# A change to a kernel

A Trainium2 kernel in raw Bass. Each change is traced through the code before it is run; then its result is given, and at the end why.

## The inputs

From the reference program:

~~~python
kernel_name = 'mk_flamingo_gated_d1_seqx_r8_60bf08'
~~~

The reference program's inputs, by name, type and shape:

~~~text
x: float32 [8, 128, 512]
ctx_4096: float32 [8, 128, 512]
g_xattn: float32 [1]
g_ffn: float32 [1]
L0_xattn_Wq: float32 [4096, 512]
L0_xattn_Wk: float32 [1024, 512]
L0_xattn_Wv: float32 [1024, 512]
L0_xattn_Wd: float32 [512, 4096]
L0_ffn_gate_q: int32 [1792, 512]
L0_ffn_gate_absmax: float32 [14336]
L0_ffn_up_q: int32 [1792, 512]
L0_ffn_up_absmax: float32 [14336]
L0_ffn_down_q: int32 [512, 1792]
L0_ffn_down_absmax: float32 [14336]
~~~

## The kernel

This version passes the check below. Parts that the changes do not touch are left out, as marked.

~~~python
from contextlib import ExitStack
import concourse.bass as bass
from concourse import mybir
ALU = mybir.AluOpType
ACT = mybir.ActivationFunctionType
F32 = mybir.dt.float32
F32R = mybir.dt.float32r
I32 = mybir.dt.int32
AX_X = mybir.AxisListType.X
P = 128
B, S, D = 8, 128, 512
TOK = B * S
HALF = TOK // 2
KT = D // P
NG, NE = 8, 4
M = 1792
MT = M // P
SCALE = float(P) ** -0.5
EPS = 1e-5
MASKED = -3.0e38
# ... lines 21 to 44 stand in the diff
    (10, 11): (0.0918029248714447, -0.029296472668647766),
    (12, 13): (0.12190712988376617, -0.16882582008838654),
# ... lines 47 to 49 left out
    (4, 5): (0.09966793656349182, 0.014562436379492283),
    (6, 7): (0.09105003625154495, 0.0),
# ... lines 52 to 69 stand in the diff
            return (on or stack).enter_context(nc.sbuf_tensor(name, shape, dt))
        def sem(name):
            return stack.enter_context(nc.semaphore(name))
        banks = [stack.enter_context(nc.psum_tensor(f"bank{i}", [P, D], F32)) for i in range(8)]
        proj_ps, s_ps, t_ps, o_ps, y_ps = banks[0:2], banks[2:4], banks[4], banks[5], banks[6:8]
# ... lines 75 to 88 left out
        line_at = sb("line_at", [P, 16])
        attn = ExitStack()
# ... lines 91 to 102 stand in the diff
        bias = [sb(f"bias{i}", [P, NE], F32, attn) for i in range(2)]
        rsum = [sb(f"rsum{i}", [P, NE], F32, attn) for i in range(2)]
        rinv = [sb(f"rinv{i}", [P, NE], F32, attn) for i in range(2)]
        q_raw = sb("q_raw", [P, CH], I32, attn)
        absmax = sb("absmax", [P, CH], F32, attn)
        q_c = [sb(f"q_c{i}", [P, CH], F32, attn) for i in range(2)]
# ... lines 109 to 112 left out
        pt_hi = sb("pt_hi", [P, NE, P], F32R, attn)
        pt_lo = sb("pt_lo", [P, NE, P], F32R, attn)
# ... lines 115 to 130 left out
        w_in = [sem(f"w_in{i}") for i in range(2)]
# ... lines 132 to 140 left out
        w_hi_done, w_split = sem("w_hi_done"), sem("w_split")
        proj_done, proj_hi, proj_split = sem("proj_done"), sem("proj_hi"), sem("proj_split")
# ... lines 143 to 145 left out
        o_done, ot_hi_done, ot_split = sem("o_done"), sem("ot_hi_done"), sem("ot_split")
        y_done, y_added = sem("y_done"), sem("y_added")
# ... lines 148 to 153 left out
        def f32(ap):
            return ap.bitcast(F32)
        def flat(tile):
            return tile[:, :, :].rearrange("p a b -> p (a b)")
        def flat4(tile):
            return tile[:, :, :, :].rearrange("p a k m -> p (a k m)")
        def h_cols(j, t=None):
            at, n = (j * TOK, TOK) if t is None else (j * TOK + t * HALF, HALF)
            return h[:, :, :].rearrange("p j t -> p (j t)")[:, bass.ds(at, n)]
        def wq(w, kt, e):
            at = e // 2 * W_QH + (kt * 2 + e % 2) * P
            return w[:, at:at + P]
# ... lines 166 to 197 stand in the diff
            if done:
                dve.wait_ge(y_added, (NG - 1) * B + b + 1)
# ... lines 200 to 202 left out
            dve.wait_ge(stats_done, done + b + 1)
            nc.vector.bn_aggr(mv[:, b, :], stats[:, b, :]).then_inc(mv_done, 1)
            dve.wait_ge(mv_done, done + b + 1)
            nc.vector.tensor_scalar(eps_var[:, b:b + 1], mv[:, b, 1:2], EPS, None, ALU.add).then_inc(eps_done, 1)
        def ln_power(pool, done, b):
            pool.wait_ge(eps_done, done + b + 1)
            nc.gpsimd.tensor_tensor(rstd[:, b:b + 1], eps_var[:, b:b + 1], minus_half[:, b:b + 1], ALU.pow).then_inc(rstd_done, 1)
        def ln_norm(dve, done, b):
            dve.wait_ge(rstd_done, done + b + 1)
            wait_past(dve, ln_turned, done + b - 1)
            nc.vector.tensor_scalar(xn[b % 2][:, :], xs[:, b, :], mv[:, b, 0:1], rstd[:, b:b + 1],
                                    ALU.subtract, ALU.mult).then_inc(xn_done, 1)
        def ln_turn(pe, done, b):
            pe.wait_ge(xn_done, done + b + 1)
            wait_past(pe, ln_split, done + b - 1)
            for k in range(KT):
                mm = nc.tensor.transpose(ln_bank(done, b)[:, k * P:(k + 1) * P], xn[b % 2][:, k * P:(k + 1) * P], ident[:, :])
            mm.then_inc(ln_turned, 1)
        def ln_high(act, done, b):
            act.wait_ge(ln_turned, done + b + 1)
            nc.scalar.activation(ln_hi[:, :, b * P:(b + 1) * P], ln_bank(done, b)[:, :].rearrange("p (k t) -> p k t", k=KT),
                                 ACT.Copy).then_inc(ln_hi_done, 1)
        def ln_low(dve, done, b):
            dve.wait_ge(ln_hi_done, done + b + 1)
            at = slice(b * P, (b + 1) * P)
            nc.vector.tensor_tensor(ln_lo[:, :, at], ln_bank(done, b)[:, :].rearrange("p (k t) -> p k t", k=KT),
                                    f32(ln_hi[:, :, at]), ALU.subtract).then_inc(ln_split, 1)
        block = stack.enter_context(nc.Block())
        @block.sync
        def _(sp):
# ... lines 233 to 236 left out
            for k in range(KT):
                sp.dma_start(ctx_raw[:, k, :], ctx_t[k * P:(k + 1) * P, :]).then_inc(ctx_in[k], 16)
            for b in range(4, B):
                load_x(b)
            sp.dma_start(gate_raw[:, :], gates.partition_broadcast(P)).then_inc(gates_in, 16)
            def load_q(c):
                wait_past(sp, qc_done, c)
                sp.dma_start(q_raw[:, :], ff_q[:, bass.ds(c * CH, CH)]).then_inc(q_in, 16)
            def load_absmax(c):
                for i in range(2):
                    sp.dma_start(absmax[64 * i:64 * (i + 1), :],
                                 ff_absmax[i, bass.ds(c * CH, CH)].partition_broadcast(64)).then_inc(absmax_in, 16)
            def store(c):
                sp.wait_ge(w_scaled, c + 1)
                sp.dma_start(ff_w[:, bass.ds(c * CH, CH)], w_out[:, :]).then_inc(w_stored, 16)
# ... lines 252 to 259 left out
            def load_gu(j, i, free):
                if free:
                    sp.wait_ge(gu_split, j - 1)
                sp.dma_start(gu_raw[i][:, :], ff_w[:, bass.ds(j * FF_J, 2 * D)]).then_inc(gu_in[i], 16)
            def load_dn(j, i, free):
# ... lines 265 to 271 stand in the diff
            for c in range(CHUNKS - 3, CHUNKS):
                store(c)
# ... lines 274 to 277 left out
            sp.wait_ge(w_stored, 16 * CHUNKS)
# ... lines 279 to 284 left out
            for b in range(B):
                sp.wait_ge(fin_done, b + 1)
                sp.dma_start(out[b], xs[:, b, :]).then_inc(out_done, 16)
# ... lines 288 to 307 stand in the diff
                                        ALU.mult).then_inc(norm_done, 1)
            def scale(c, i, ahead):
                pool.wait_ge(qc_done, c + (1 + ahead))
                pool.wait_ge(absmax_in, (c + 1) * 32)
                wait_past(pool, w_stored, c * 16)
                pool.wait_ge(env_done, c + 1)
                nc.gpsimd.tensor_tensor(w_out[:, :], line[i][8, 9][:, :], absmax[:, :], ALU.mult).then_inc(w_scaled, 1)
            def chunk(c, i):
                if isinstance(c, int) and c < 2:
                    pool.wait_ge(qc_done, c + 1)
                else:
                    scale(c - 2, i, 2)
# ... lines 320 to 346 stand in the diff
            pool.wait_ge(ident_zero, 1)
            nc.gpsimd.affine_select(out=ident[:, :], in_=ident[:, :], compare_op=ALU.not_equal, fill=1.0, base=0,
# ... lines 349 to 352 left out
            pool.wait_ge(half_set, 1)
# ... lines 354 to 380 stand in the diff
            with pool.Fori(0, MT // 2) as jj:
                for i in range(2):
# ... lines 383 to 402 stand in the diff
                    ins = nc.scalar.activation(prob[i][:, e, :], prob[i][:, e, :], ACT.Exp, bias=bias[i][:, e:e + 1],
                                               scale=SCALE, accum_out=rsum[i][:, e:e + 1])
                ins.then_inc(exp_done, 1)
            def pt_high(n):
                act.wait_ge(t_done, n + 1)
                nc.scalar.activation(flat(pt_hi), t_ps[:, :], ACT.Copy).then_inc(pt_hi_done, 1)
            def ot_high(n):
                act.wait_ge(o_done, n + 1)
                nc.scalar.activation(flat(ot_hi), o_ps[:, :], ACT.Copy).then_inc(ot_hi_done, 1)
            def chunk(c, i):
                act.wait_ge(qc_done, c + 1)
                wait_past(act, w_scaled, c - 1)
                for key in ACT_LINES:
# ... lines 416 to 442 stand in the diff
                ln_high(act, 0, b)
            first_piece(1)
            for b in range(2, 4):
                ln_high(act, 0, b)
            first_piece(2)
            for k in range(KT):
# ... lines 449 to 477 stand in the diff
                    wait_past(act, h_done, 2 * j + (t - 1))
                    nc.scalar.activation(silu[t][:, :], g_ps[i][t][:, :], ACT.Silu).then_inc(silu_done, 1)
            def down_parts(jj, i):
# ... lines 481 to 483 left out
                nc.scalar.activation(dn_hi[i][:, :], dn_raw[i][:, :], ACT.Copy).then_inc(dn_hi_done, 1)
                if isinstance(jj, int):
                    act.wait_ge(h_done, 2 * j + 2)
                nc.scalar.activation(h_hi[i][:, :], h_cols(j), ACT.Copy).then_inc(hh_done, 1)
# ... lines 488 to 497 left out
            with act.Fori(1, MT // 2) as jj:
                for i in range(2):
# ... lines 500 to 508 stand in the diff
                nc.vector.tensor_tensor(prob[i][:, :, :], s_ps[i][:, :].rearrange("p (e k) -> p e k", e=NE),
                                        mask[:, :].unsqueeze(1).to_broadcast([P, NE, P]), ALU.add).then_inc(s_masked, 1)
                dve.wait_ge(s_masked, n + 1)
                nc.vector.tensor_reduce(bias[i][:, :], prob[i][:, :, :], AX_X, ALU.max).then_inc(max_done, 1)
                dve.wait_ge(max_done, n + 1)
                nc.vector.tensor_scalar(bias[i][:, :], bias[i][:, :], -SCALE, None, ALU.mult).then_inc(bias_done, 1)
            def rinvs(n, i):
                dve.wait_ge(exp_done, n + 1)
                nc.vector.reciprocal(rinv[i][:, :], rsum[i][:, :]).then_inc(rinv_done, 1)
            def pt_low(n):
                dve.wait_ge(pt_hi_done, n + 1)
                nc.vector.tensor_tensor(flat(pt_lo), t_ps[:, :], f32(flat(pt_hi)), ALU.subtract).then_inc(pt_split, 1)
            def ot_low(n):
                dve.wait_ge(ot_hi_done, n + 1)
                nc.vector.tensor_tensor(flat(ot_lo), o_ps[:, :], f32(flat(ot_hi)), ALU.subtract).then_inc(ot_split, 1)
            def add_y(n, b):
                dve.wait_ge(y_done, n + 1)
                nc.vector.scalar_tensor_tensor(xs[:, b, :], y_ps[b % 2][:, :], gate[:, 0:1], xs[:, b, :],
                                               ALU.mult, ALU.add).then_inc(y_added, 1)
            def codes(c, i):
                dve.wait_ge(q_in, (c + 1) * 16)
                nc.vector.tensor_scalar(q_c[i][:, :], q_raw[:, :], -7.0, None, ALU.add).then_inc(qc_done, 1)
            def envelope(c, i, steps):
# ... lines 532 to 545 left out
                nc.vector.scalar_tensor_tensor(low[:, :], q_c[i][:, :], LINE[6, 7][0], low[:, :],
# ... lines 547 to 584 stand in the diff
                if b < B:
                    ln_stats(dve, 0, b)
                if 1 <= b <= B:
                    ln_norm(dve, 0, b - 1)
                if b >= 2:
                    ln_low(dve, 0, b - 2)
            for b in range(3):
                first_ln(b)
            first_piece(0)
            first_ln(3)
            first_piece(1)
            first_ln(4)
            first_piece(2)
# ... lines 598 to 621 stand in the diff
                    j = jj * 2 + i
# ... lines 623 to 627 left out
            with dve.Fori(0, MT // 2) as jj:
                for i in range(2):
                    j = jj * 2 + i
                    dve.wait_ge(hh_done, j + 1)
                    nc.vector.tensor_tensor(h_lo[i][:, :], h_cols(j), f32(h_hi[i][:, :]), ALU.subtract).then_inc(h_split, 1)
# ... lines 633 to 637 left out
        def _(pe):
            def product(dst, terms):
                for i, (a_hi, a_lo, b_hi, b_lo) in enumerate(terms):
                    nc.tensor.matmul(dst, a_hi, b_lo, start=(i == 0), stop=False)
# ... lines 642 to 665 stand in the diff
                at = slice(b % 2 * P, (b % 2 + 1) * P)
                keys = slice(b * P, (b + 1) * P)
                for e in range(NE):
# ... lines 669 to 718 stand in the diff
            pe.wait_ge(ln_split, 2)
            for i in range(PROJ_AHEAD):
                if i == 2:
# ... lines 722 to 739 stand in the diff
                                                      for k in range(KT)]).then_inc((g_done, u_done)[a], 1)
# ... lines 741 to 747 left out
            pe.wait_ge(ln_split, LN_T + B // 2)
# ... lines 749 to 752 left out
            pe.wait_ge(ln_split, LN_T + B)
# ... lines 754 to 760 left out
            def down(jj, first, last):
                for i in range(2):
# ... lines 763 to 765 left out
                    for b in range(B):
# ... lines 767 to 769 left out
                        mm = nc.tensor.matmul(banks[b][:, :], h_hi[i][:, toks], dn_hi[i][:, :], start=False, stop=(last and i == 1))
                        if last and i == 1:
                            mm.then_inc(fin_ready, 1)
                    if not (last and i == 1):
                        mm.then_inc(down_done, 1)
            down(0, True, False)
            with pe.Fori(1, MT // 2 - 1) as jj:
                down(jj, False, False)
            down(MT // 2 - 1, False, True)
_INS = ['x', 'ctx_4096', 'g_xattn', 'g_ffn', 'L0_xattn_Wq', 'L0_xattn_Wk', 'L0_xattn_Wv', 'L0_xattn_Wd',
        'L0_ffn_gate_q', 'L0_ffn_gate_absmax', 'L0_ffn_up_q', 'L0_ffn_up_absmax', 'L0_ffn_down_q', 'L0_ffn_down_absmax']
# ... lines 781 to 787 stand in the diff
    down = L0_ffn_down_q.reshape(D, MT, P).transpose(2, 1, 0)
    gu_absmax = [a.reshape(MT, P, KT, 2).transpose(3, 0, 2, 1).reshape(2, MT, D) for a in (L0_ffn_gate_absmax, L0_ffn_up_absmax)]
    down_absmax = L0_ffn_down_absmax.reshape(D, MT, 2).transpose(2, 1, 0)
    return {
# ... lines 792 to 798 stand in the diff
def kernel(**inputs):
# ... lines 800 to 809 left out
~~~

## The check

Each version is built for the chip and then run in the instruction-level simulator with its race detector on. The run must end, and the outputs must be finite and agree with the reference within bounds. A version can fail by a data race, a semaphore race, a deadlock, NaN or inf, wrong values, a read of memory that it has not written, or a refusal by the build. The simulator fills memory that was never written with NaN and refuses most reads of bytes that still belong to an earlier tile. The race detector takes semaphore waits and drains, with what follows from them, as order. Queue order serves between TensorE's matmuls and transposes, except in the row-tile case below; on another engine it does not order a compute instruction's write after an earlier compute instruction's read, whatever the distance. It also counts as data races, when nothing orders them, two engines on one PSUM bank and 32-partition quadrant, reads included; two matmuls from different row tiles of one tiling mode into one bank and quadrant; and two Pool instructions in which different Q7 cores both read or both write the same 16 partitions, the cores being counted from each operand's start partition. A wait on an engine's compute instruction covers its earlier compute instructions. Most reads of SBUF or PSUM bytes last written under another tensor's name are refused, padding included.

## Change 1, to the kernel above

~~~diff
--- before.py
+++ after.py
@@ -21,24 +21,28 @@
 W_QH = KT * 2 * P
 W_K = KT * P
 W_D = NE * D
-W_G = 2 * W_QH + 2 * W_K + W_D
-PIECE_COLS = ((W_G - W_D, W_D // 2), (W_G - W_D // 2, W_D // 2), (2 * W_QH, W_K), (2 * W_QH + W_K, W_K), (0, W_QH), (W_QH, W_QH))
-PIECES, PIECES_AHEAD = 6, 4
-PIECE = W_D // 2
-FIRST_PIECES = (4, 5, 2, 3)
-PIECES_AT = {2: (0, 1), 3: (2,), 4: (3,), 5: (4,), 6: (5,)}
+W_G = 2 * W_QH + W_K + W_D
+W_V = KT * 2 * P
+PIECE_COLS = {"q0": (0, W_QH), "q1": (W_QH, W_QH), "k": (2 * W_QH, W_K), "d0": (W_G - W_D, W_D // 2), "d1": (W_G - W_D // 2, W_D // 2),
+              "v0": (W_G, W_V // 2), "v1": (W_G + W_V // 2, W_V // 2)}
+PIECE = W_QH
 FF_J = 3 * D
 FF = MT * FF_J
 CHUNKS = NG * B
 CH = FF // CHUNKS
+TURN, TURNS = 2 * B, NG // 2
 T_LAG, O_LAG, Y_LAG, TURN_LAG = 1, 2, 3, 5
 LN_T = B
-TILES = (("q", 1, 0), ("k", 1), ("q", 1, 1), ("v", 1), ("q", 2, 0), ("v", 2), ("q", 2, 1), ("v", 3), ("q", 3, 0), ("q", 3, 1),
-         ("k", 0), ("q", 0, 0), ("q", 0, 1), ("v", 0))
-TILES_AT = ((0, 1), (2, 3), (4, 5), (6, 7), (8,), (9, 10), (11,), (12, 13))
-PROJ, PROJ_AHEAD = len(TILES), 4
-PROJ_OWN = PROJ - PROJ_AHEAD
-FIRST_TILES = (11, 12, 10, 13)
+TILES = ((0, "q0", 1), (0, "k", 1), (1, "q1", 1), (1, "v", 2), (2, "q0", 2), (3, "q1", 2), (3, "v", 3), (4, "q0", 3),
+         (5, "q1", 3), (5, "k", 0), (6, "q0", 0), (7, "q1", 0),
+         (8, "q0", 1), (8, "k", 1), (9, "q1", 1), (10, "q0", 2), (11, "q1", 2), (12, "q0", 3),
+         (13, "q1", 3), (13, "k", 0), (14, "q0", 0), (14, "v", 0), (15, "q1", 0), (15, "v", 1))
+PROJ, PROJ_AHEAD = len(TILES), 5
+FIRST_TILES = (20, 22, 19, 21, 23)
+PIECES = ((2, "d0"), (2, "d1"), (3, "k"), (5, "q0"), (6, "q1"),
+          (10, "d0"), (10, "d1"), (11, "k"), (12, "v0"), (12, "v1"), (13, "q0"), (14, "q1"))
+PIECES_AHEAD = 5
+FIRST_PIECES = (10, 11, 7, 8, 9)
 PAIR = 2 * P
 LINE = {
     (8, 9): (0.08134990185499191, -0.001769605907611549),
@@ -52,18 +56,23 @@
 }
 ACT_LINES = ((8, 9), (14, 15), (0, 1), (10, 11))
 POOL_LINES = ((2, 3), (4, 5), (12, 13))
-def tile_no(*tile):
-    return TILES.index(tile)
-def slot_tiles(b, last):
-    return tuple(n for n in (TILES_AT[b] if b < B else ()) if n < PROJ_OWN or not last)
-def second_tile(g, b, last):
-    if b == 0:
-        return () if isinstance(g, int) and g == 0 else tuple(n - PROJ for n in TILES_AT[-1][1:])
-    return slot_tiles(b - 1, last)[1:]
+def latest(things, slot, name, *more):
+    found = [n for n, (at, *what) in enumerate(things) if what == [name, *more]]
+    return max([n for n in found if things[n][0] < slot], default=found[-1] - len(things))
+def slot_things(things, s, ahead, last):
+    return tuple(n for n, thing in enumerate(things) if thing[0] == s and (n < len(things) - ahead or not last))
+def slot_tiles(s, last):
+    return slot_things(TILES, s, PROJ_AHEAD, last)
+def slot_pieces(s, last):
+    return slot_things(PIECES, s, PIECES_AHEAD, last)
+def second_tile(turn, s, last):
+    if s == 0:
+        return () if isinstance(turn, int) and turn == 0 else tuple(n - PROJ for n in slot_tiles(TURN - 1, False)[1:])
+    return slot_tiles(s - 1, last)[1:]
 def wait_past(engine, semaphore, count):
     if not isinstance(count, int) or count > 0:
         engine.wait_ge(semaphore, count)
-def flamingo(nc, x, ctx_t, gates, w_groups, ff_q, ff_absmax, out):
+def flamingo(nc, x, ctx_t, gates, w_groups, w_v, ff_q, ff_absmax, out):
     ff_w = nc.dram_tensor("ff_dequantised", (P, FF), F32, kind="Internal").ap()
     with ExitStack() as stack:
         def sb(name, shape, dt=F32, on=None):
@@ -91,12 +100,12 @@
         ctx_hi = sb("ctx_hi", [P, KT, TOK], F32R, attn)
         ctx_lo = sb("ctx_lo", [P, KT, TOK], F32R, attn)
         w_raw = [sb(f"w_raw{i}", [P, PIECE], F32, attn) for i in range(2)]
-        w_hi = sb("w_hi", [P, W_G], F32R, attn)
-        w_lo = sb("w_lo", [P, W_G], F32R, attn)
+        w_hi = sb("w_hi", [P, W_G + W_V], F32R, attn)
+        w_lo = sb("w_lo", [P, W_G + W_V], F32R, attn)
         k_hi = sb("k_hi", [P, TOK], F32R, attn)
         k_lo = sb("k_lo", [P, TOK], F32R, attn)
-        v_hi = sb("v_hi", [P, B, P], F32R, attn)
-        v_lo = sb("v_lo", [P, B, P], F32R, attn)
+        v_hi = sb("v_hi", [P, B, 2, P], F32R, attn)
+        v_lo = sb("v_lo", [P, B, 2, P], F32R, attn)
         q_hi = sb("q_hi", [P, 2, NE, PAIR], F32R, attn)
         q_lo = sb("q_lo", [P, 2, NE, PAIR], F32R, attn)
         prob = [sb(f"prob{i}", [P, NE, P], F32, attn) for i in range(2)]
@@ -166,32 +175,34 @@
         def wk(w, kt):
             return w[:, 2 * W_QH + kt * P:2 * W_QH + (kt + 1) * P]
         def wv(w, kt):
-            return w[:, 2 * W_QH + W_K + kt * P:2 * W_QH + W_K + (kt + 1) * P]
+            return w[:, W_G + kt * PAIR:W_G + (kt + 1) * PAIR]
         def wd(w, e):
             at = W_G - W_D + e * D
             return w[:, at:at + D]
-        def proj_src(n, bank):
-            return bank[:, 0:PAIR] if TILES[n][0] == "v" else bank[:, :]
         def proj_dst(n, v, k, q):
-            kind, at = TILES[n][:2]
-            if kind == "v":
-                return v[:, at * 2:(at + 1) * 2, :].rearrange("p b d -> p (b d)")
-            if kind == "k":
+            _, name, at = TILES[n]
+            if name == "v":
+                return v[:, at * 2:(at + 1) * 2, :, :].rearrange("p b g d -> p (b g d)")
+            if name == "k":
                 return k[:, at * HALF:(at + 1) * HALF]
-            heads = TILES[n][2] * 2
+            heads = int(name[1]) * 2
             return q[:, at % 2, heads:heads + 2, :].rearrange("p e t -> p (e t)")
-        def made(g, n):
-            return g * PROJ + (PROJ_AHEAD + n)
-        def nproj(g, n):
-            return g * PROJ + (PROJ_AHEAD + n + 1)
-        def npiece(g, p):
-            return g * PIECES + (PIECES_AHEAD + p + 1)
-        def piece(p, raw, w):
-            at, n = PIECE_COLS[p]
-            return raw[p % 2][:, 0:n], w[:, at:at + n]
-        def batch_of(g, b, lag):
-            n = g * B + (b - lag)
-            return None if isinstance(n, int) and not 0 <= n < NG * B else n
+        def made(turn, n):
+            return turn * PROJ + (PROJ_AHEAD + n)
+        def proj_bank(n):
+            return proj_ps[(PROJ_AHEAD + n) % 2]
+        def nproj(turn, n):
+            return turn * PROJ + (PROJ_AHEAD + n + 1)
+        def npiece(turn, p):
+            return turn * len(PIECES) + (PIECES_AHEAD + p + 1)
+        def piece(p, w):
+            at, n = PIECE_COLS[PIECES[p][1]]
+            return w[:, at:at + n]
+        def piece_raw(p, i):
+            return w_raw[i][:, 0:PIECE_COLS[PIECES[p][1]][1]]
+        def before(turn, s, lag):
+            n = turn * TURN + (s - lag)
+            return (None if isinstance(n, int) and not 0 <= n < NG * B else n), (s - lag) % B
         def ln_bank(done, b):
             return (proj_ps if done else y_ps)[b % 2]
         def ln_stats(dve, done, b):
@@ -265,7 +276,7 @@
                 if free:
                     sp.wait_ge(dn_split, j - 1)
                 sp.dma_start(dn_raw[i][:, :], ff_w[:, bass.ds(j * FF_J + 2 * D, D)]).then_inc(dn_in[i], 16)
-            sp.wait_ge(proj_done, nproj(NG - 1, tile_no("v", 3)))
+            sp.wait_ge(proj_done, nproj(TURNS - 1, latest(TILES, TURN, "k", 1)))
             sp.wait_ge(w_stored, 16 * (CHUNKS - 3))
             for i in range(2):
                 load_gu(i, i, False)
@@ -288,20 +299,27 @@
             sp.wait_ge(out_done, 16 * B)
         @block.gpsimd
         def _(pool):
-            def load_w(g, p):
-                at, n = PIECE_COLS[p]
-                of = g if p < 2 else g + 1
-                pool.dma_start(w_raw[p % 2][:, 0:n], w_groups[of, :, at:at + n]).then_inc(w_in[p % 2], 16)
-            def low_w(g, p):
-                raw, lo = piece(p, w_raw, w_lo)
-                pool.wait_ge(w_hi_done, npiece(g, p))
-                nc.gpsimd.tensor_tensor(lo, raw, f32(piece(p, w_raw, w_hi)[1]), ALU.subtract).then_inc(w_split, 1)
-            def next_w(g, pieces):
+            def load_w(turn, p, i):
+                slot, name = PIECES[p]
+                if name[0] == "v":
+                    half = int(name[1]) * (W_V // 2)
+                    src = w_v[turn + 1, :, half:half + W_V // 2]
+                else:
+                    at, n = PIECE_COLS[name]
+                    src = w_groups[turn * 2 + (slot // B + (name[0] != "d")), :, at:at + n]
+                pool.dma_start(piece_raw(p, i), src).then_inc(w_in[i], 16)
+            def low_w(turn, p):
+                pool.wait_ge(w_hi_done, npiece(turn, p))
+                nc.gpsimd.tensor_tensor(piece(p, w_lo), piece_raw(p, (PIECES_AHEAD + p) % 2), f32(piece(p, w_hi)),
+                                        ALU.subtract).then_inc(w_split, 1)
+            def next_w(turn, pieces, last):
                 for p in pieces:
-                    low_w(g, p)
+                    low_w(turn, p)
                 for p in pieces:
-                    pool.wait_ge(w_split, npiece(g, p))
-                    load_w(g + (p + 2) // PIECES, (p + 2) % PIECES)
+                    if last and p + 2 >= len(PIECES) - PIECES_AHEAD:
+                        continue
+                    pool.wait_ge(w_split, npiece(turn, p))
+                    load_w(turn + (p + 2) // len(PIECES), (p + 2) % len(PIECES), (PIECES_AHEAD + p) % 2)
             def norm(n, i):
                 pool.wait_ge(rinv_done, n + 1)
                 nc.gpsimd.tensor_tensor(prob[i][:, :, :], prob[i][:, :, :], rinv[i][:, :].unsqueeze(2).to_broadcast([P, NE, P]),
@@ -320,27 +338,24 @@
                 for key in POOL_LINES:
                     a, o = LINE[key]
                     nc.gpsimd.tensor_scalar(line[i][key][:, :], q_c[i][:, :], a, o, ALU.mult, ALU.add).then_inc(pool_lines, 1)
-            def slot(g, b, last):
-                if b < B:
-                    chunk(g * B + b, b % 2)
-                    norm(g * B + b, b % 2)
-                elif b < B + 2:
-                    scale(g * B + b - 2, b % 2, 0)
-                if not last:
-                    next_w(g, PIECES_AT.get(b, ()))
-                elif b == Y_LAG - 1:
-                    for p in PIECES_AT[b]:
-                        low_w(g, p)
-                if last and 0 <= b - Y_LAG < B:
-                    ln_power(pool, LN_T, b - Y_LAG)
+            def slot(turn, s, last):
+                n, b = before(turn, s, 0)
+                if s < TURN:
+                    chunk(n, b % 2)
+                    norm(n, b % 2)
+                elif s < TURN + 2:
+                    scale(turn * TURN + s - 2, b % 2, 0)
+                next_w(turn, slot_pieces(s, last), last)
+                if last and s - Y_LAG >= B:
+                    ln_power(pool, LN_T, s - Y_LAG - B)
             def low_gu(j, i):
                 pool.wait_ge(gu_hi_done, j + 1)
                 nc.gpsimd.tensor_tensor(flat4(gu_lo[i]), gu_raw[i][:, :], f32(flat4(gu_hi[i])), ALU.subtract).then_inc(gu_split, 1)
             def low_dn(j, i):
                 pool.wait_ge(dn_hi_done, j + 1)
                 nc.gpsimd.tensor_tensor(dn_lo[i][:, :], dn_raw[i][:, :], f32(dn_hi[i][:, :]), ALU.subtract).then_inc(dn_split, 1)
-            load_w(-1, FIRST_PIECES[0])
-            load_w(-1, FIRST_PIECES[1])
+            load_w(-1, FIRST_PIECES[0], 0)
+            load_w(-1, FIRST_PIECES[1], 1)
             nc.gpsimd.memset(ident[:, :], 0.0).then_inc(ident_zero, 1)
             nc.gpsimd.memset(mask[:, :], 0.0).then_inc(mask_zero, 1)
             nc.gpsimd.memset(minus_half[:, :], -0.5).then_inc(half_set, 1)
@@ -354,27 +369,30 @@
             for b in range(3):
                 ln_power(pool, 0, b)
             pool.wait_ge(w_split, 1)
-            load_w(-1, FIRST_PIECES[2])
+            load_w(-1, FIRST_PIECES[2], 0)
             ln_power(pool, 0, 3)
             pool.wait_ge(w_split, 2)
-            load_w(-1, FIRST_PIECES[3])
+            load_w(-1, FIRST_PIECES[3], 1)
+            pool.wait_ge(w_split, 3)
+            load_w(-1, FIRST_PIECES[4], 0)
             for k in range(0, KT, 2):
                 pool.wait_ge(ctx_hi_done, k + 1)
                 nc.gpsimd.tensor_tensor(ctx_lo[:, k, :], ctx_raw[:, k, :], f32(ctx_hi[:, k, :]), ALU.subtract).then_inc(ctx_split, 1)
             for b in range(4, B):
                 ln_power(pool, 0, b)
-            for i in range(2):
-                pool.wait_ge(w_split, i + 3)
-                load_w(0, i)
-            for b in range(B):
-                slot(0, b, False)
-            with pool.Fori(1, NG - 1) as g:
-                for b in range(B):
-                    slot(g, b, False)
-            for b in range(B + Y_LAG):
-                slot(NG - 1, b, True)
-                if b >= B + 1:
-                    low_gu(b - B - 1, b - B - 1)
+            pool.wait_ge(w_split, 4)
+            load_w(0, 0, 1)
+            pool.wait_ge(w_split, 5)
+            load_w(0, 1, 0)
+            for s in range(TURN):
+                slot(0, s, False)
+            with pool.Fori(1, TURNS - 1) as turn:
+                for s in range(TURN):
+                    slot(turn, s, False)
+            for s in range(TURN + Y_LAG):
+                slot(TURNS - 1, s, True)
+                if s >= TURN + 1:
+                    low_gu(s - TURN - 1, s - TURN - 1)
             with pool.Fori(1, MT // 2) as jj:
                 for i in range(2):
                     low_gu(jj * 2 + i, i)
@@ -383,20 +401,21 @@
                     low_dn(jj * 2 + i, i)
         @block.scalar
         def _(act):
-            def high_part(p):
-                raw, hi = piece(p, w_raw, w_hi)
-                nc.scalar.activation(hi, raw, ACT.Copy).then_inc(w_hi_done, 1)
-            def high_w(g, p):
-                act.wait_ge(w_in[p % 2], g * (PIECES // 2 * 16) + (p // 2 + PIECES_AHEAD // 2 + 1) * 16 )
-                if p < 2:
-                    wait_past(act, y_done, g * B)
+            def high_part(p, i):
+                nc.scalar.activation(piece(p, w_hi), piece_raw(p, i), ACT.Copy).then_inc(w_hi_done, 1)
+            def high_w(turn, p):
+                slot, name = PIECES[p]
+                nth = PIECES_AHEAD + p
+                act.wait_ge(w_in[nth % 2], turn * (len(PIECES) // 2 * 16) + (nth // 2 + 1) * 16)
+                if name[0] == "d":
+                    wait_past(act, y_done, turn * TURN + slot // B * B)
                 else:
-                    used = {2: ("k", 1), 3: ("v", 3), 4: ("q", 3, 0), 5: ("q", 3, 1)}[p]
-                    act.wait_ge(proj_done, nproj(g, tile_no(*used)))
-                high_part(p)
-            def proj_high(done, n, i):
+                    user = ("v", 3) if name[0] == "v" else (name, 3 if name[0] == "q" else 1)
+                    wait_past(act, proj_done, nproj(turn, latest(TILES, slot, *user)))
+                high_part(p, nth % 2)
+            def proj_high(done, n, bank):
                 act.wait_ge(proj_done, done + 1)
-                nc.scalar.activation(proj_dst(n, v_hi, k_hi, q_hi), proj_src(n, proj_ps[i]), ACT.Copy).then_inc(proj_hi, 1)
+                nc.scalar.activation(proj_dst(n, v_hi, k_hi, q_hi), bank[:, :], ACT.Copy).then_inc(proj_hi, 1)
             def exps(n, i):
                 act.wait_ge(bias_done, n + 1)
                 for e in range(NE):
@@ -416,27 +435,31 @@
                     fn = ACT.Relu if key == (8, 9) else ACT.Identity
                     nc.scalar.activation(line[i][key][:, :], q_c[i][:, :], fn, bias=line_at[:, key[0]:key[0] + 1],
                                          scale=LINE[key][0]).then_inc(act_lines, 1)
-            def slot(g, b, last):
-                for n in second_tile(g, b, last):
-                    proj_high(made(g, n), n, n % 2)
-                if b < B:
-                    exps(g * B + b, b % 2)
-                if (n := batch_of(g, b, O_LAG)) is not None:
+            def slot(turn, s, last):
+                for n in second_tile(turn, s, last):
+                    proj_high(made(turn, n), n, proj_bank(n))
+                if s < TURN:
+                    n, b = before(turn, s, 0)
+                    exps(n, b % 2)
+                n, _ = before(turn, s, O_LAG)
+                if n is not None:
                     ot_high(n)
-                if (n := batch_of(g, b, T_LAG)) is not None:
+                n, _ = before(turn, s, T_LAG)
+                if n is not None:
                     pt_high(n)
-                for p in PIECES_AT.get(b, ()):
-                    if p < 2 or not last:
-                        high_w(g, p)
-                if b < B:
-                    chunk(g * B + b, b % 2)
-                for n in slot_tiles(b, last)[:1]:
-                    proj_high(made(g, n), n, n % 2)
-                if last and 0 <= b - TURN_LAG < B:
-                    ln_high(act, LN_T, b - TURN_LAG)
+                for p in slot_pieces(s, last):
+                    high_w(turn, p)
+                if s < TURN:
+                    chunk(turn * TURN + s, s % 2)
+                for n in slot_tiles(s, last)[:1]:
+                    proj_high(made(turn, n), n, proj_bank(n))
+                if last and s - TURN_LAG >= B:
+                    ln_high(act, LN_T, s - TURN_LAG - B)
             def first_piece(i):
                 act.wait_ge(w_in[i % 2], (i // 2 + 1) * 16)
-                high_part(FIRST_PIECES[i])
+                high_part(FIRST_PIECES[i], i % 2)
+            def first_tile(i):
+                proj_high(i, FIRST_TILES[i], proj_ps[i % 2])
             act.wait_ge(line_at_set, len(ACT_LINES))
             first_piece(0)
             for b in range(2):
@@ -449,29 +472,28 @@
                 act.wait_ge(ctx_in[k], 16)
                 nc.scalar.activation(ctx_hi[:, k, :], ctx_raw[:, k, :], ACT.Copy).then_inc(ctx_hi_done, 1)
                 if k < 2:
-                    proj_high(k, FIRST_TILES[k], k)
+                    first_tile(k)
             first_piece(3)
-            for b in range(4, 6):
-                ln_high(act, 0, b)
-            for i in range(2):
-                proj_high(2 + i, FIRST_TILES[2 + i], i)
-            for b in range(6, B):
-                ln_high(act, 0, b)
+            first_piece(4)
+            for i in range(2, PROJ_AHEAD):
+                first_tile(i)
+                for b in range(2 * i, min(2 * i + 2, B)):
+                    ln_high(act, 0, b)
             act.wait_ge(gates_in, 16)
             nc.scalar.activation(gate[:, :], gate_raw[:, :], ACT.Tanh).then_inc(gate_done, 1)
-            for b in range(B):
-                slot(0, b, False)
-            with act.Fori(1, NG - 1) as g:
-                for b in range(B):
-                    slot(g, b, False)
+            for s in range(TURN):
+                slot(0, s, False)
+            with act.Fori(1, TURNS - 1) as turn:
+                for s in range(TURN):
+                    slot(turn, s, False)
             def high_gu(j, i, pair):
                 act.wait_ge(gu_in[i], (pair + 1) * 16)
                 wait_past(act, u_done, 2 * (j - 1))
                 nc.scalar.activation(flat4(gu_hi[i]), gu_raw[i][:, :], ACT.Copy).then_inc(gu_hi_done, 1)
-            for b in range(B + TURN_LAG):
-                slot(NG - 1, b, True)
-                if B <= b < B + 2:
-                    high_gu(b - B, b - B, 0)
+            for s in range(TURN + TURN_LAG):
+                slot(TURNS - 1, s, True)
+                if TURN <= s < TURN + 2:
+                    high_gu(s - TURN, s - TURN, 0)
             def silus(j, i):
                 for t in range(2):
                     act.wait_ge(g_done, 2 * j + (t + 1))
@@ -500,9 +522,9 @@
                     down_parts(jj, i)
         @block.vector
         def _(dve):
-            def proj_low(done, n, i):
+            def proj_low(done, n, bank):
                 dve.wait_ge(proj_hi, done + 1)
-                nc.vector.tensor_tensor(proj_dst(n, v_lo, k_lo, q_lo), proj_src(n, proj_ps[i]),
+                nc.vector.tensor_tensor(proj_dst(n, v_lo, k_lo, q_lo), bank[:, :],
                                         f32(proj_dst(n, v_hi, k_hi, q_hi)), ALU.subtract).then_inc(proj_split, 1)
             def softmax(n, i):
                 dve.wait_ge(s_done, n + 1)
@@ -547,38 +569,45 @@
                                                ALU.mult, ALU.min).then_inc(env_step, 1)
                 dve.wait_ge(env_step, c * 6 + 6)
                 nc.vector.scalar_tensor_tensor(up[:, :], low[:, :], 0.0, up[:, :], ALU.min, ALU.add).then_inc(env_done, 1)
-            def slot(g, b, last):
-                if b < B:
-                    softmax(g * B + b, b % 2)
-                for n in second_tile(g, b, last):
-                    proj_low(made(g, n), n, n % 2)
-                env = batch_of(g, b, 1) if b <= B else None
-                if env is not None:
-                    envelope(env, (b - 1) % 2, "first")
-                if (n := batch_of(g, b, Y_LAG)) is not None:
-                    add_y(n, (b - Y_LAG) % B)
-                if b < B:
-                    rinvs(g * B + b, b % 2)
-                if (n := batch_of(g, b, O_LAG)) is not None:
+            def slot(turn, s, last):
+                if s < TURN:
+                    n, b = before(turn, s, 0)
+                    softmax(n, b % 2)
+                for n in second_tile(turn, s, last):
+                    proj_low(made(turn, n), n, proj_bank(n))
+                chunk, i = before(turn, s, 1) if s <= TURN else (None, 0)
+                if chunk is not None:
+                    envelope(chunk, i % 2, "first")
+                n, b = before(turn, s, Y_LAG)
+                if n is not None:
+                    add_y(n, b)
+                if s < TURN:
+                    n, b = before(turn, s, 0)
+                    rinvs(n, b % 2)
+                n, _ = before(turn, s, O_LAG)
+                if n is not None:
                     ot_low(n)
-                if (n := batch_of(g, b, T_LAG)) is not None:
+                n, _ = before(turn, s, T_LAG)
+                if n is not None:
                     pt_low(n)
-                if last and 0 <= b - Y_LAG < B:
-                    ln_stats(dve, LN_T, b - Y_LAG)
-                if last and 0 <= b - Y_LAG - 1 < B:
-                    ln_norm(dve, LN_T, b - Y_LAG - 1)
-                if env is not None:
-                    envelope(env, (b - 1) % 2, "rest")
-                if b < (B - 1 if last else B):
-                    codes(g * B + b + 1, (b + 1) % 2)
-                for n in slot_tiles(b, last)[:1]:
-                    proj_low(made(g, n), n, n % 2)
-                if last and 0 <= b - TURN_LAG < B:
-                    ln_low(dve, LN_T, b - TURN_LAG)
+                if last and B + Y_LAG <= s < TURN + Y_LAG:
+                    ln_stats(dve, LN_T, s - Y_LAG - B)
+                if last and B + Y_LAG + 1 <= s < TURN + Y_LAG + 1:
+                    ln_norm(dve, LN_T, s - Y_LAG - 1 - B)
+                if chunk is not None:
+                    envelope(chunk, i % 2, "rest")
+                if s < (TURN - 1 if last else TURN):
+                    codes(turn * TURN + (s + 1), (s + 1) % 2)
+                for n in slot_tiles(s, last)[:1]:
+                    proj_low(made(turn, n), n, proj_bank(n))
+                if last and s - TURN_LAG >= B:
+                    ln_low(dve, LN_T, s - TURN_LAG - B)
             def first_piece(i):
-                raw, lo = piece(FIRST_PIECES[i], w_raw, w_lo)
                 dve.wait_ge(w_hi_done, i + 1)
-                nc.vector.tensor_tensor(lo, raw, f32(piece(FIRST_PIECES[i], w_raw, w_hi)[1]), ALU.subtract).then_inc(w_split, 1)
+                nc.vector.tensor_tensor(piece(FIRST_PIECES[i], w_lo), piece_raw(FIRST_PIECES[i], i % 2),
+                                        f32(piece(FIRST_PIECES[i], w_hi)), ALU.subtract).then_inc(w_split, 1)
+            def first_tile(i):
+                proj_low(i, FIRST_TILES[i], proj_ps[i % 2])
             for key in ACT_LINES:
                 nc.vector.memset(line_at[:, key[0]:key[0] + 1], LINE[key][1]).then_inc(line_at_set, 1)
             def first_ln(b):
@@ -598,24 +627,24 @@
             for k in range(1, KT, 2):
                 dve.wait_ge(ctx_hi_done, k + 1)
                 nc.vector.tensor_tensor(ctx_lo[:, k, :], ctx_raw[:, k, :], f32(ctx_hi[:, k, :]), ALU.subtract).then_inc(ctx_split, 1)
-                proj_low(k // 2, FIRST_TILES[k // 2], k // 2)
+                first_tile(k // 2)
             first_piece(3)
-            for b in range(5, 8):
-                first_ln(b)
-            for i in range(2):
-                proj_low(2 + i, FIRST_TILES[2 + i], i)
-            for b in range(8, B + 2):
-                first_ln(b)
+            first_piece(4)
+            first_ln(5)
+            for i in range(2, PROJ_AHEAD):
+                first_tile(i)
+                for b in range(2 * i + 2, min(2 * i + 4, B + 2)):
+                    first_ln(b)
             codes(0, 0)
             dve.wait_ge(gate_done, 1)
             dve.wait_ge(mask_done, 1)
-            for b in range(B):
-                slot(0, b, False)
-            with dve.Fori(1, NG - 1) as g:
-                for b in range(B):
-                    slot(g, b, False)
-            for b in range(B + TURN_LAG):
-                slot(NG - 1, b, True)
+            for s in range(TURN):
+                slot(0, s, False)
+            with dve.Fori(1, TURNS - 1) as turn:
+                for s in range(TURN):
+                    slot(turn, s, False)
+            for s in range(TURN + TURN_LAG):
+                slot(TURNS - 1, s, True)
             dve.wait_ge(w_stored, 16 * CHUNKS)
             with dve.Fori(0, MT // 2) as jj:
                 for i in range(2):
@@ -642,24 +671,23 @@
                     nc.tensor.matmul(dst, a_lo, b_hi, start=False, stop=False)
                     mm = nc.tensor.matmul(dst, a_hi, b_hi, start=False, stop=(i == len(terms) - 1))
                 return mm
-            def project(done, n, i):
+            def project(done, n, dst):
                 wait_past(pe, proj_split, done - 1)
-                kind, at = TILES[n][:2]
-                dst = proj_ps[i]
-                if kind == "v":
+                _, name, at = TILES[n]
+                if name == "v":
                     for t in range(2):
                         toks = slice((at * 2 + t) * P, (at * 2 + t + 1) * P)
-                        mm = product(dst[:, t * P:(t + 1) * P],
+                        mm = product(dst[:, t * PAIR:(t + 1) * PAIR],
                                      [(ctx_hi[:, k, toks], ctx_lo[:, k, toks], wv(w_hi, k), wv(w_lo, k)) for k in range(KT)])
-                elif kind == "q":
+                elif name == "k":
+                    cols = slice(at * HALF, (at + 1) * HALF)
+                    mm = product(dst[:, :], [(wk(w_hi, k), wk(w_lo, k), ctx_hi[:, k, cols], ctx_lo[:, k, cols]) for k in range(KT)])
+                else:
                     cols = slice(at * PAIR, (at + 1) * PAIR)
                     for t in range(2):
-                        e = TILES[n][2] * 2 + t
+                        e = int(name[1]) * 2 + t
                         mm = product(dst[:, t * PAIR:(t + 1) * PAIR],
                                      [(wq(w_hi, k, e), wq(w_lo, k, e), ln_hi[:, k, cols], ln_lo[:, k, cols]) for k in range(KT)])
-                else:
-                    cols = slice(at * HALF, (at + 1) * HALF)
-                    mm = product(dst[:, :], [(wk(w_hi, k), wk(w_lo, k), ctx_hi[:, k, cols], ctx_lo[:, k, cols]) for k in range(KT)])
                 mm.then_inc(proj_done, 1)
             def scores(n, b):
                 wait_past(pe, s_masked, n - 1)
@@ -669,50 +697,52 @@
                     mm = product(s_ps[b % 2][:, e * P:(e + 1) * P],
                                  [(q_hi[:, b // 2 % 2, e, at], q_lo[:, b // 2 % 2, e, at], k_hi[:, keys], k_lo[:, keys])])
                 mm.then_inc(s_done, 1)
-            def turn(n, i):
+            def turn_over(n, i):
                 pe.wait_ge(norm_done, n + 1)
                 wait_past(pe, pt_split, n)
                 for e in range(NE):
                     mm = nc.tensor.transpose(t_ps[:, e * P:(e + 1) * P], prob[i][:, e, :], ident[:, :])
                 mm.then_inc(t_done, 1)
-            def attend(n, b):
+            def attend(n, b, of):
                 pe.wait_ge(pt_split, n + 1)
                 wait_past(pe, ot_split, n)
-                product(o_ps[:, :], [(v_hi[:, b, :], v_lo[:, b, :], flat(pt_hi), flat(pt_lo))]).then_inc(o_done, 1)
-            def out_project(g, n, b):
+                product(o_ps[:, :], [(v_hi[:, b, of, :], v_lo[:, b, of, :], flat(pt_hi), flat(pt_lo))]).then_inc(o_done, 1)
+            def out_project(n, b, half_of_wd):
                 pe.wait_ge(ot_split, n + 1)
                 wait_past(pe, y_added, n - 1)
                 for e in range(NE):
                     if b == 0 and e % 2 == 0:
-                        pe.wait_ge(w_split, npiece(g, e // 2))
+                        pe.wait_ge(w_split, half_of_wd[e // 2])
                     nc.tensor.matmul(y_ps[b % 2][:, :], ot_hi[:, e, :], wd(w_lo, e), start=(e == 0), stop=False)
                     nc.tensor.matmul(y_ps[b % 2][:, :], ot_lo[:, e, :], wd(w_hi, e), start=False, stop=False)
                     mm = nc.tensor.matmul(y_ps[b % 2][:, :], ot_hi[:, e, :], wd(w_hi, e), start=False, stop=(e == NE - 1))
                 mm.then_inc(y_done, 1)
-            q_for = {0: tile_no("q", 0, 1) - PROJ, 2: tile_no("q", 1, 1), 4: tile_no("q", 2, 1), 6: tile_no("q", 3, 1)}
-            v_for = {0: tile_no("v", 0) - PROJ, 2: tile_no("v", 1), 4: tile_no("v", 2), 6: tile_no("v", 3)}
-            pieces_for = {tile_no("k", 0): 2, tile_no("q", 0, 0): 4, tile_no("q", 0, 1): 5}
-            def slot(g, b, last):
-                if b < B:
-                    if b in q_for:
-                        pe.wait_ge(proj_split, nproj(g, q_for[b]))
-                    scores(g * B + b, b)
-                if (n := batch_of(g, b, Y_LAG)) is not None:
-                    out_project(g, n, (b - Y_LAG) % B)
-                if (n := batch_of(g, b, O_LAG)) is not None:
-                    if b >= O_LAG and b - O_LAG in v_for:
-                        pe.wait_ge(proj_split, nproj(g, v_for[b - O_LAG]))
-                    attend(n, (b - O_LAG) % B)
-                if (n := batch_of(g, b, T_LAG)) is not None:
-                    turn(n, (b - T_LAG) % 2)
-                for t in slot_tiles(b, last):
-                    if t in pieces_for:
-                        pe.wait_ge(w_split, npiece(g, pieces_for[t]))
-                    project(made(g, t), t, t % 2)
-                if last and b == TURN_LAG:
-                    pe.wait_ge(proj_split, nproj(g, tile_no("q", 3, 0)))
-                if last and 0 <= b - TURN_LAG < 6:
-                    ln_turn(pe, LN_T, b - TURN_LAG)
+            def slot(turn, s, last):
+                if s < TURN:
+                    n, b = before(turn, s, 0)
+                    if b % 2 == 0:
+                        pe.wait_ge(proj_split, nproj(turn, latest(TILES, s, "q1", b // 2)))
+                    scores(n, b)
+                n, b = before(turn, s, Y_LAG)
+                if n is not None:
+                    out_project(n, b, [npiece(turn, latest(PIECES, s, name)) for name in ("d0", "d1")])
+                n, b = before(turn, s, O_LAG)
+                if n is not None:
+                    if O_LAG <= s < B + O_LAG and b % 2 == 0:
+                        pe.wait_ge(proj_split, nproj(turn, latest(TILES, s, "v", b // 2)))
+                    attend(n, b, (s - O_LAG) // B % 2)
+                n, b = before(turn, s, T_LAG)
+                if n is not None:
+                    turn_over(n, b % 2)
+                for t in slot_tiles(s, last):
+                    _, name, at = TILES[t]
+                    if at == 0:
+                        pe.wait_ge(w_split, npiece(turn, latest(PIECES, s, "v1" if name == "v" else name)))
+                    project(made(turn, t), t, proj_bank(t))
+                if last and s == B + TURN_LAG:
+                    pe.wait_ge(proj_split, nproj(turn, latest(TILES, s, "q0", 3)))
+                if last and 0 <= s - TURN_LAG - B < 6:
+                    ln_turn(pe, LN_T, s - TURN_LAG - B)
             pe.wait_ge(ident_done, 1)
             for b in range(2):
                 ln_turn(pe, 0, b)
@@ -722,18 +752,19 @@
                     for b in range(2, 4):
                         ln_turn(pe, 0, b)
                     pe.wait_ge(ctx_split, KT)
-                pe.wait_ge(w_split, i + 1)
-                project(i, FIRST_TILES[i], i % 2)
-            for b in range(4, B):
-                ln_turn(pe, 0, b)
+                pe.wait_ge(w_split, i + 1 if i < 3 else 5)
+                project(i, FIRST_TILES[i], proj_ps[i % 2])
+                for b in range(2 * i, min(2 * i + 2, B)):
+                    if i >= 2:
+                        ln_turn(pe, 0, b)
             pe.wait_ge(ln_split, B)
-            for b in range(B):
-                slot(0, b, False)
-            with pe.Fori(1, NG - 1) as g:
-                for b in range(B):
-                    slot(g, b, False)
-            for b in range(B + Y_LAG):
-                slot(NG - 1, b, True)
+            for s in range(TURN):
+                slot(0, s, False)
+            with pe.Fori(1, TURNS - 1) as turn:
+                for s in range(TURN):
+                    slot(turn, s, False)
+            for s in range(TURN + Y_LAG):
+                slot(TURNS - 1, s, True)
             def hidden_tile(i, a, t):
                 cols = slice(t * HALF, (t + 1) * HALF)
                 product((g_ps, u_ps)[a][i][t][:, :], [(gu_hi[i][:, a, k, :], gu_lo[i][:, a, k, :], ln_hi[:, k, cols], ln_lo[:, k, cols])
@@ -781,7 +812,8 @@
 def lay_out(x, ctx_4096, g_xattn, g_ffn, L0_xattn_Wq, L0_xattn_Wk, L0_xattn_Wv, L0_xattn_Wd,
             L0_ffn_gate_q, L0_ffn_gate_absmax, L0_ffn_up_q, L0_ffn_up_absmax, L0_ffn_down_q, L0_ffn_down_absmax):
     import numpy as np
-    kv = [w.reshape(NG, P, KT, P).transpose(0, 3, 2, 1).reshape(NG, P, KT * P) for w in (L0_xattn_Wk, L0_xattn_Wv)]
+    wk = L0_xattn_Wk.reshape(NG, P, KT, P).transpose(0, 3, 2, 1).reshape(NG, P, KT * P)
+    wv = L0_xattn_Wv.reshape(NG // 2, 2 * P, KT, P).transpose(0, 3, 2, 1).reshape(NG // 2, P, KT * 2 * P)
     wq = L0_xattn_Wq.reshape(NG, 2, 2 * P, KT, P).transpose(0, 4, 1, 3, 2).reshape(NG, P, KT * NE * P)
     wd = L0_xattn_Wd.reshape(D, NG, NE, P).transpose(1, 3, 2, 0).reshape(NG, P, NE * D)
     gu = [q.reshape(MT, P, KT, P).transpose(3, 0, 2, 1).reshape(P, MT, D) for q in (L0_ffn_gate_q, L0_ffn_up_q)]
@@ -792,7 +824,8 @@
         "x": x,
         "ctx_t": ctx_4096.reshape(TOK, D).T,
         "gates": np.concatenate([g_xattn, g_ffn]),
-        "w_groups": np.concatenate([wq, *kv, wd], axis=2),
+        "w_groups": np.concatenate([wq, wk, wd], axis=2),
+        "w_v": wv,
         "ff_q": np.concatenate([*gu, down], axis=2).reshape(P, FF),
         "ff_absmax": np.concatenate([*gu_absmax, down_absmax], axis=2).reshape(2, FF),
     }
~~~

### Trace

1. Hunks in order.
 - Constants: `W_G` drops V, `W_V` is new, `TURN` = 16 slots (two groups), 24 `TILES`, 12 `PIECES`, 5 of each ahead.
 - Helpers: `latest`, `slot_things`, `second_tile`.
 - SBUF: `w_hi`/`w_lo` become `[P, W_G + W_V]`, `v_hi`/`v_lo` become `[P, B, 2, P]`.
 - Index helpers: `wv`, `proj_dst`, `made`, `proj_bank`, `npiece`, `piece_raw`, `before`.
 - Sync: the wait before the gate/up loads names tile `("k", 1)`.
 - Pool: `load_w`, `low_w`, `next_w`, `slot`, five first pieces.
 - Scalar, Vector, TensorE: the same slots, first tiles, `w_hi_done`, `w_split`, `proj_done`, `proj_hi`, `proj_split`.
 - Layout: `wk`, `wv` by pairs of groups, a new input `w_v`.

2. Sizes. `W_QH` = 1024, `W_K` = 512, `W_D` = 2048. Old `W_G` = 5120 columns; new `W_G` = 4608, plus `W_V` = 1024, gives 5632. Each of `w_hi`, `w_lo` grows 2048 B. Each of `v_hi`, `v_lo` goes from 4096 B to 8192 B. `PIECE` stays 1024. Growth is 12,288 B per partition, so the space needs a sum (step 8).

3. Do tile counts agree at the start? `FIRST_TILES = (20, 22, 19, 21, 23)` is q0, q1, k, v0, v1. Turn 0 slot 0 waits `nproj(0, 22-24)` = 4, so the first four tiles are split, k and v0 included. Attend at slot 2 waits for v0 with count 3, already covered by the 4. v1 at slot 4 waits 5. The first loop tile, n=0, is `made` 5 in bank 1; its `proj_split` wait of 4 covers tile 3, bank 1's last user. Consistent.

4. Do middle tiles overwrite live data? v 2 is made at slot 1 (batches 4, 5); the earlier second-group attend of batch 5 ran at slot 15. v 3 at slot 3: batch 7's earlier attend is slot 17, that is slot 1. v 0 at slot 14 comes after second-half attends at slots 10 and 11; v 1 at slot 15 comes after batch 3's at slot 13. q 1 at slot 0 writes half 1, last read by scores at slots 14 and 15. k 1 at slot 0 follows scores 4 to 7; k 0 at slot 5 follows scores 0 to 3. `proj_high` waits `proj_done`, and TensorE completes matmuls in program order, as the Trainium skill's page "TensorE: Matmul & The Clock Gate" states. Each write is thus after the reads. A V tile fills 2×256 = 512 fp32 columns, one bank, and its two groups run one after the other.

5. Pieces. Parity: 12 is even, and `nth = 5 + p`. p=0 is nth 5, buffer 1, third load there: wait 48. `load_w(0, 0, 1)` follows `w_split` 4, which covers first piece 3 in that buffer. Overwrites of `w_hi`: d at slot 10 waits `y_done` turn·16+8, and batch 7's output product is in TensorE slot 10, fed by `ot_split` 8 from Vector slot 9. k at slot 3 waits tile 1; q0 at slot 5 tile 7; q1 at slot 6 tile 8; v0 and v1 at slot 12 tile 6; q0 at slot 13 tile 17; q1 at slot 14 tile 18. Readers: k at slot 5 waits piece 2, q0 at slot 6 piece 3, v at slot 14 piece 9, q1 at slot 15 piece 11. Source groups: d at slot 10 gives turn·2+1, k at slot 11 gives turn·2+2; `w_v[turn + 1]` reaches 3 at turn 2. In the last turn, pieces 0 to 6 remain, and p=5, 6 skip loads. These waits close.

6. Could start-up cycle? Pool loads the fifth piece after `w_split` 3. That comes from Vector's `first_piece(2)`, after `first_ln(4)`, whose `ln_low(2)` needs TensorE's `ln_turn(2)` at `i == 2`. Projects 0 and 1 ahead of it need `ln_split` 2 and `w_split` 1 and 2. Then project 3 waits `w_split` 5, which Vector reaches after `first_tile(1)`. `ln_turn(6)` waits `ln_split` 5, made in `first_ln(6)` after `first_tile(2)`; Scalar issues `ln_high(4)` right after its tile 2. No cycle.

7. Last turn. Tile 18 (bank 1) is at slot 13; `ln_turn` 0 uses bank 0 after a wait on tile 17. `ln_turn` 1 at slot 14 follows the scores wait on tile 18. Statistics for batch 0 start at slot 11, after its second-group `add_y` in that slot. Sync's `latest(TILES, TURN, "k", 1)` is tile 13, slot 8; v 3 is tile 6 and k 0 is not made again, so it is the last reader of `ctx_hi`. No order is missing there.

8. Does the space hold? These are live together during attention; shapes follow from printed uses. Bytes per partition, new version:
 - `xs` 16,384; `ln_hi`+`ln_lo` 32,768; `ctx_hi`+`ctx_lo` 32,768: 81,920.
 - `w_raw` 8,192; `w_hi`+`w_lo` 45,056: 135,168.
 - k 8,192; v 16,384; q 16,384: 176,128.
 - `prob` 4,096; pt 4,096; ot 4,096; `xn` 4,096: 192,512.
 - `CH` = 21,504/64 = 336, 1,344 B: `q_raw`, `absmax`, `w_out`, two `q_c` = 6,720; seven lines twice = 18,816: 218,048.
 - `ident`, `mask` 1,024: 219,072.
 The Trainium skill's page "SBUF — State Buffer" gives about 208 KiB = 212,992 B after the DMA scratch. The set is 6,080 B over before small statistics and `ctx_raw`.

9. Can any of these share bytes? `xn` serves start-up beside `w_raw`, and from slot 12 of the last turn beside `prob`, pt and ot, so it cannot lie over either. Lines are doubled: Scalar writes chunk c while `envelope` may still read chunk c-1. `ctx_raw` (16,384) is used only at the start and may lie over lines; its placement and the line allocation are left out. The same set before the change was 206,784 B, inside 212,992; with a separate `ctx_raw` it would be 223,168. If `ctx_raw` does stand alone, the new total is 235,456, above even the 229,376 active bytes. If it shares, the new total exceeds 212,992. Only a shared `ctx_raw` together with a smaller DMA scratch would fit, and the code that would set that is not printed.

10. Forecast. The orders traced in steps 3 to 7 all close. The one fault found is the 12 KiB growth of `w_hi`, `w_lo`, `v_hi`, `v_lo`, which pushes the live set past usable SBUF. It would be met first, when the build allocates the tensors, before any instruction runs. The doubt is the unseen allocation lines and the scratch size.

Verdict before the run: the build refuses it (chance of passing: 36 in 100).

### Result

The version passed the check.

## Why change 1 passed

A near version deadlocked:

~~~text
DeadlockException: Deadlock detected!
simulate(): machine quiescent with 58 timeline(s) still parked — deadlock:
  core 0 I-1123: parked on SemWait { wait: SyncWait { sync_type: semaphore, id: 135, ant_name: Some("ln_turned"), wait_mode: sem_ge_imm, wait_value: Some(5), wait_reg: None }, receive_overhead_ns: 8 }
  core 0 I-234: parked on SemWait { wait: SyncWait { sync_type: semaphore, id: 132, ant_name: Some("eps_done"), wait_mode: sem_ge_imm, wait_value: Some(8), wait_reg: None }, receive_overhead_ns: 35 }
[cut]
~~~

From that version to this one:

~~~diff
--- before.py
+++ after.py
@@ -476,10 +476,8 @@
             first_piece(3)
             first_piece(4)
-            for b in range(4, 6):
-                ln_high(act, 0, b)
             for i in range(2, PROJ_AHEAD):
                 first_tile(i)
-            for b in range(6, B):
-                ln_high(act, 0, b)
+                for b in range(2 * i, min(2 * i + 2, B)):
+                    ln_high(act, 0, b)
             act.wait_ge(gates_in, 16)
             nc.scalar.activation(gate[:, :], gate_raw[:, :], ACT.Tanh).then_inc(gate_done, 1)
@@ -633,10 +631,9 @@
             first_piece(3)
             first_piece(4)
-            for b in range(5, 8):
-                first_ln(b)
+            first_ln(5)
             for i in range(2, PROJ_AHEAD):
                 first_tile(i)
-            for b in range(8, B + 2):
-                first_ln(b)
+                for b in range(2 * i + 2, min(2 * i + 4, B + 2)):
+                    first_ln(b)
             codes(0, 0)
             dve.wait_ge(gate_done, 1)
@@ -758,6 +755,7 @@
                 pe.wait_ge(w_split, i + 1 if i < 3 else 5)
                 project(i, FIRST_TILES[i], proj_ps[i % 2])
-            for b in range(4, B):
-                ln_turn(pe, 0, b)
+                for b in range(2 * i, min(2 * i + 2, B)):
+                    if i >= 2:
+                        ln_turn(pe, 0, b)
             pe.wait_ge(ln_split, B)
             for s in range(TURN):
~~~

The risky place is start-up, where two projection banks now serve five tiles. `project(4, ...)` runs `wait_past(pe, proj_split, done - 1)`, which is 3, so tile 2 must be split first.

In the near version TensorE's queue held all five projections ahead of `ln_turn` 4. Scalar put `ln_high` 4 before `first_tile(2)`, and Vector put `first_ln` 6, with its `ln_low` 4, before it too. TensorE needed the split of tile 2, and that split needed turn 4, queued behind `project(4, ...)`.

The message fits: `ln_turned` 5 is what `ln_high` 4 waits for (likely I-1123). `eps_done` 8 is Pool's `ln_power` 7 (likely I-234), whose statistics come in `first_ln` 7, which Vector never reaches. With four tiles ahead the largest such wait was 2, and tiles 0 and 1 were split earlier.

Now `for b in range(2 * i, min(2 * i + 2, B)):` puts turns 4 and 5 after projection 2, and 6 and 7 after projection 3; Scalar and Vector follow suit. `ln_turn` 7 needs `xn_done` 8 from `first_ln(8)`, after tile 3, which is already projected. The rule is in the code: each queue runs in order, and no wait may need something behind it.

On a chip. No chip run of this version is shown, and a pass in the simulator leaves that open.

The trace in hindsight. Steps 8 to 10 went wrong. Step 8 held the set to "212,992 B" and found it "6,080 B over"; step 10 called this "the one fault found". The arithmetic recounts, but a complete live set and a firm limit were assumed without the allocations. Step 9 computed 223,168 B for the passing code with a separate `ctx_raw`, already above that limit. So either bytes were shared or the limit was not binding, and the total could not be formed. The step also named a layout that would fit, so the sum could not carry the verdict. The run shows that the tensors fit, not how.

Step 6 reached the right place and its "No cycle" is true, but incomplete: it never visited `project(4, ...)` with its `proj_split` 3, nor `ln_turn` 7 with `xn_done` 8. Following those two through Vector's `first_tile(i)` and `first_ln(b)` order, both printed, closes the start-up risk that the near version fell to.

To carry over. When a prologue gains one more tile over two banks, follow the new tile's bank-free wait through every engine's queue and check that nothing it needs is queued behind it. A space sum that cannot be completed, and that already strains on the passing code, should not decide the forecast.
